# Prologue and steady-state reordering of the attention megakernel: double-buffered parts in DRAM, first query spread shared with the ScalarE queue, later loads and Pool work rearranged

A Trainium2 kernel in raw Bass, reviewed for correctness before it was run.

## The reference

~~~python
import numpy as np
import jax
import jax.numpy as jnp
def _softmax(x, axis=-1):
    return jax.nn.softmax(x, axis=axis)
def _gelu(x):
    return jax.nn.gelu(x, approximate=True)
def _silu(x):
    return jax.nn.silu(x)
def _sigmoid(x):
    return jax.nn.sigmoid(x)
def _layernorm(x, axis=-1, eps=1e-05):
    m = jnp.mean(x, axis=axis, keepdims=True)
    v = jnp.var(x, axis=axis, keepdims=True)
    return (x - m) / jnp.sqrt(v + eps)
def _scatter_add(tgt, idx, src, axis=0):
    return tgt.at[idx].add(src)
def _segment_sum(src, seg, n):
    return jax.ops.segment_sum(src, seg, n)
kernel_name = 'mk_seq_preln_d1_jaxref_r8_f6f91c'
def setup_inputs(seed: int=0):
    np.random.seed(seed)
    _w = jnp.asarray
    def _L0_attn_setup():
        import jax, jax.numpy as jnp
        import numpy as np
        NUM_HEAD = 16
        D_Q = 64
        D_KV = 64
        ROPE_BASE = 10000.0
        def _cos_sin(seq_len, dim):
            pos = jnp.arange(seq_len, dtype=jnp.float32)[:, None]
            ids = jnp.arange(dim // 2, dtype=jnp.float32)
            theta = ROPE_BASE ** (-2.0 * ids) / (dim // 2)
            r = pos * theta[None, :]
            return (jnp.cos(r), jnp.sin(r))
        def _rope(x, cos, sin):
            b, s, d = x.shape
            xv = x.reshape(b, s, d // 2, 2)
            x0, x1 = (xv[..., 0], xv[..., 1])
            out = jnp.stack([x0 * cos - x1 * sin, x1 * cos + x0 * sin], axis=-1)
            return out.reshape(b, s, d)
        key = jax.random.key(seed)
        ks = jax.random.split(key, 10)
        d_model, d_q, d_kv = (128, D_Q, D_KV)
        b, s = (2, 256)
        w = lambda k, i, o: jax.random.normal(k, (i, o), dtype=jnp.float32) * 0.02
        return {'x': jax.random.normal(ks[0], (b, s, d_model), dtype=jnp.float32), 'Wd_q_w': w(ks[1], d_model, d_q), 'Wd_q_b': jnp.zeros((d_q,), jnp.float32), 'Wu_q_w': w(ks[2], d_q, d_model), 'Wu_q_b': jnp.zeros((d_model,), jnp.float32), 'Wq_r_w': w(ks[3], d_q, d_model), 'Wq_r_b': jnp.zeros((d_model,), jnp.float32), 'Wk_r_w': w(ks[4], d_model, d_model), 'Wk_r_b': jnp.zeros((d_model,), jnp.float32), 'Wd_kv_w': w(ks[5], d_model, d_kv), 'Wd_kv_b': jnp.zeros((d_kv,), jnp.float32), 'Wu_k_w': w(ks[6], d_kv, d_model), 'Wu_k_b': jnp.zeros((d_model,), jnp.float32), 'Wu_v_w': w(ks[7], d_kv, d_model), 'Wu_v_b': jnp.zeros((d_model,), jnp.float32), 'Wo_w': w(ks[8], d_model, d_model), 'Wo_b': jnp.zeros((d_model,), jnp.float32)}
    _L0_attn_in = _L0_attn_setup()
    def _L0_ffn_setup():
        import jax, jax.numpy as jnp
        import numpy as np
        B, S, D_MODEL, D_FF, N_EXPERTS, TOP_K = (4, 128, 128, 512, 24, 2)
        key = jax.random.key(seed)
        ks = jax.random.split(key, 7)
        sd = 1.0 / np.sqrt(D_MODEL)
        sf = 1.0 / np.sqrt(D_FF)
        return {'x': jax.random.normal(ks[0], (B, S, D_MODEL), jnp.float32), 'gate_w': jax.random.uniform(ks[1], (D_MODEL, N_EXPERTS), jnp.float32, -sd, sd), 'gate_b': jax.random.uniform(ks[2], (N_EXPERTS,), jnp.float32, -sd, sd), 'w1': jax.random.uniform(ks[3], (N_EXPERTS, D_MODEL, D_FF), jnp.float32, -sd, sd), 'b1': jax.random.uniform(ks[4], (N_EXPERTS, D_FF), jnp.float32, -sd, sd), 'w2': jax.random.uniform(ks[5], (N_EXPERTS, D_FF, D_MODEL), jnp.float32, -sf, sf), 'b2': jax.random.uniform(ks[6], (N_EXPERTS, D_MODEL), jnp.float32, -sf, sf)}
    _L0_ffn_in = _L0_ffn_setup()
    _d = {'L0_attn_x': _L0_attn_in['x'], 'L0_attn_Wd_q_w': _L0_attn_in['Wd_q_w'], 'L0_attn_Wd_q_b': _L0_attn_in['Wd_q_b'], 'L0_attn_Wu_q_w': _L0_attn_in['Wu_q_w'], 'L0_attn_Wu_q_b': _L0_attn_in['Wu_q_b'], 'L0_attn_Wq_r_w': _L0_attn_in['Wq_r_w'], 'L0_attn_Wq_r_b': _L0_attn_in['Wq_r_b'], 'L0_attn_Wk_r_w': _L0_attn_in['Wk_r_w'], 'L0_attn_Wk_r_b': _L0_attn_in['Wk_r_b'], 'L0_attn_Wd_kv_w': _L0_attn_in['Wd_kv_w'], 'L0_attn_Wd_kv_b': _L0_attn_in['Wd_kv_b'], 'L0_attn_Wu_k_w': _L0_attn_in['Wu_k_w'], 'L0_attn_Wu_k_b': _L0_attn_in['Wu_k_b'], 'L0_attn_Wu_v_w': _L0_attn_in['Wu_v_w'], 'L0_attn_Wu_v_b': _L0_attn_in['Wu_v_b'], 'L0_attn_Wo_w': _L0_attn_in['Wo_w'], 'L0_attn_Wo_b': _L0_attn_in['Wo_b'], 'L0_ffn_gate_w': _L0_ffn_in['gate_w'], 'L0_ffn_gate_b': _L0_ffn_in['gate_b'], 'L0_ffn_w1': _L0_ffn_in['w1'], 'L0_ffn_b1': _L0_ffn_in['b1'], 'L0_ffn_w2': _L0_ffn_in['w2'], 'L0_ffn_b2': _L0_ffn_in['b2']}
    _x0 = _d['L0_attn_x']
    _d['L0_attn_x'] = jax.random.normal(jax.random.fold_in(jax.random.key(seed), 1), (16, 256, 128), dtype=_x0.dtype)
    del _x0
    return _d
def reference(L0_attn_x, L0_attn_Wd_q_w, L0_attn_Wd_q_b, L0_attn_Wu_q_w, L0_attn_Wu_q_b, L0_attn_Wq_r_w, L0_attn_Wq_r_b, L0_attn_Wk_r_w, L0_attn_Wk_r_b, L0_attn_Wd_kv_w, L0_attn_Wd_kv_b, L0_attn_Wu_k_w, L0_attn_Wu_k_b, L0_attn_Wu_v_w, L0_attn_Wu_v_b, L0_attn_Wo_w, L0_attn_Wo_b, L0_ffn_gate_w, L0_ffn_gate_b, L0_ffn_w1, L0_ffn_b1, L0_ffn_w2, L0_ffn_b2):
    def _L0_attn_ref(x, Wd_q_w, Wd_q_b, Wu_q_w, Wu_q_b, Wq_r_w, Wq_r_b, Wk_r_w, Wk_r_b, Wd_kv_w, Wd_kv_b, Wu_k_w, Wu_k_b, Wu_v_w, Wu_v_b, Wo_w, Wo_b):
        import jax, jax.numpy as jnp
        import numpy as np
        NUM_HEAD = 16
        D_Q = 64
        D_KV = 64
        ROPE_BASE = 10000.0
        def _cos_sin(seq_len, dim):
            pos = jnp.arange(seq_len, dtype=jnp.float32)[:, None]
            ids = jnp.arange(dim // 2, dtype=jnp.float32)
            theta = ROPE_BASE ** (-2.0 * ids) / (dim // 2)
            r = pos * theta[None, :]
            return (jnp.cos(r), jnp.sin(r))
        def _rope(x, cos, sin):
            b, s, d = x.shape
            xv = x.reshape(b, s, d // 2, 2)
            x0, x1 = (xv[..., 0], xv[..., 1])
            out = jnp.stack([x0 * cos - x1 * sin, x1 * cos + x0 * sin], axis=-1)
            return out.reshape(b, s, d)
        b, s, d_model = x.shape
        h = NUM_HEAD
        hd = d_model // h
        scale = jnp.sqrt(jnp.float32(h + D_KV + D_Q))
        def heads(t):
            return t.reshape(b, s, h, hd).transpose(0, 2, 1, 3)
        cos, sin = _cos_sin(s, d_model)
        ct_q = x @ Wd_q_w + Wd_q_b
        qt_c = heads(ct_q @ Wu_q_w + Wu_q_b)
        qt_r = heads(_rope(ct_q @ Wq_r_w + Wq_r_b, cos, sin))
        query = qt_c + qt_r
        ct_kv = x @ Wd_kv_w + Wd_kv_b
        kt_c = heads(ct_kv @ Wu_k_w + Wu_k_b)
        kt_r = heads(_rope(x @ Wk_r_w + Wk_r_b, cos, sin))
        key = kt_c + kt_r
        value = heads(ct_kv @ Wu_v_w + Wu_v_b)
        attn = jnp.einsum('bhqd,bhkd->bhqk', query, key) / scale
        attn = jax.nn.softmax(attn, axis=-1)
        out = jnp.einsum('bhqk,bhkd->bhqd', attn, value)
        out = out.transpose(0, 2, 1, 3).reshape(b, s, d_model)
        return out @ Wo_w + Wo_b
    def _L0_ffn_ref(x, gate_w, gate_b, w1, b1, w2, b2):
        import jax, jax.numpy as jnp
        import numpy as np
        B, S, D_MODEL, D_FF, N_EXPERTS, TOP_K = (4, 128, 128, 512, 24, 2)
        b, s, d = x.shape
        xt = x.reshape(-1, d)
        t = xt.shape[0]
        scores = xt @ gate_w + gate_b
        topv, topi = jax.lax.top_k(scores, TOP_K)
        gates = jax.nn.softmax(topv, axis=-1)
        cw = jnp.zeros((t, N_EXPERTS), x.dtype).at[jnp.arange(t)[:, None], topi].add(gates)
        out = jnp.zeros_like(xt)
        for e in range(N_EXPERTS):
            h = jax.nn.gelu(xt @ w1[e] + b1[e], approximate=False)
            y = h @ w2[e] + b2[e]
            out = out + cw[:, e:e + 1] * y
        return out.reshape(b, s, d)
    x = L0_attn_x
    x = x + _L0_attn_ref(_layernorm(x, axis=-1), L0_attn_Wd_q_w, L0_attn_Wd_q_b, L0_attn_Wu_q_w, L0_attn_Wu_q_b, L0_attn_Wq_r_w, L0_attn_Wq_r_b, L0_attn_Wk_r_w, L0_attn_Wk_r_b, L0_attn_Wd_kv_w, L0_attn_Wd_kv_b, L0_attn_Wu_k_w, L0_attn_Wu_k_b, L0_attn_Wu_v_w, L0_attn_Wu_v_b, L0_attn_Wo_w, L0_attn_Wo_b)
    x = x + _L0_ffn_ref(_layernorm(x, axis=-1), L0_ffn_gate_w, L0_ffn_gate_b, L0_ffn_w1, L0_ffn_b1, L0_ffn_w2, L0_ffn_b2)
    return x
_drawn_inputs = setup_inputs
def setup_inputs(seed=0):
    import zlib
    import numpy as np
    out = dict(_drawn_inputs(seed))
    spreads = {'L0_attn_Wd_q_b': (0.0, 0.8),
     'L0_attn_Wu_q_b': (0.0, 0.8),
     'L0_attn_Wq_r_b': (0.0, 0.8),
     'L0_attn_Wk_r_b': (0.0, 0.8),
     'L0_attn_Wd_kv_b': (0.0, 0.768),
     'L0_attn_Wu_k_b': (0.0, 0.8),
     'L0_attn_Wu_v_b': (0.0, 0.1),
     'L0_attn_Wo_b': (0.0, 0.1)}
    factors = {'L0_attn_Wd_q_w': 8.0,
     'L0_attn_Wu_q_w': 8.0,
     'L0_attn_Wq_r_w': 8.0,
     'L0_attn_Wk_r_w': 8.0,
     'L0_attn_Wd_kv_w': 8.0,
     'L0_attn_Wu_k_w': 8.0,
     'L0_attn_Wu_v_w': 6.039,
     'L0_ffn_b1': 4.377,
     'L0_ffn_b2': 3.14}
    for name, (base, spread) in spreads.items():
        noise = np.random.default_rng([zlib.crc32(name.encode()), seed]).standard_normal(out[name].shape)
        drawn = base * np.exp(spread * noise) if base else spread * noise
        out[name] = jnp.asarray(drawn.astype(out[name].dtype))
    for name, factor in factors.items():
        out[name] = (out[name] * factor).astype(out[name].dtype)
    return out
~~~

## The kernel before

This version passed the check below.

Parts that the change does not touch are left out, as marked.

~~~python
from contextlib import ExitStack
import numpy as np
import concourse.bass as bass
from concourse import mybir
F32 = mybir.dt.float32
BF16 = mybir.dt.bfloat16
U32 = mybir.dt.uint32
I32 = mybir.dt.int32
ALU = mybir.AluOpType
ACT = mybir.ActivationFunctionType
AX = mybir.AxisListType
P = 128
NB, S, D = 16, 256, 128
H, HD = 16, 8
DQ = 64
NE, DF, TOPK = 24, 512, 2
FC = DF // P
QT = S // P
T = NB * S
NT = T // P
NG = 4
NQ = H // NG
NP = 3
VW = 32
KR = NP * NP * HD
SCALE = float(H + 2 * DQ) ** -0.5
EPS = 1e-5
REG = T + P
ROWW = D + 4
TILES = (TOPK * T + NE * (P - 1)) // P
UNROLL, SLOTS = 8, 8
TILES = -(-TILES // UNROLL) * UNROLL
CHUNK = 4
PADR = 16
EARLY = 24
assert (NB - 4) * S * TOPK - NE * (P - 1) >= EARLY * P and EARLY % UNROLL == 0
FIRST_PLAN, TAKEN, PADDED, PLAN = 13, 16, 20, 35
C_ID = 0
C_COS = C_ID + P
C_SIN = C_COS + S
C_TRI = C_SIN + S
C_ONE = C_TRI + P
C_EXP = C_ONE + P
C_BASE = C_EXP + NE
C_PART = C_BASE + NE
C_PAD = C_PART + 1
C_OWN = C_PAD + 1
C_STEP = C_OWN + 2 * NE
C_LATE = C_STEP + 2
NCONST = C_LATE + 1
W_D = 0
W_B = W_D + P
W_KR = W_B + 8
W_U = W_KR + 2 * P
W_O = W_U + 5 * P
W_G = W_O + P
W_B1 = W_G + NE
NW = W_B1 + NE * FC
R_O, R_G = 0, P
NR = R_G + NE
# ... lines 61 to 93 left out
def build(nc, x_in, w_in, r_in, b2_in, w1_in, w2_in, c_in, rows_in, out):
    with ExitStack() as ctx:
        def sb(name, shape, dt=F32):
            return ctx.enter_context(nc.sbuf_tensor(name, shape, dt))
        def ps(name, shape):
            return ctx.enter_context(nc.psum_tensor(name, shape, F32))
        def sem(name):
            return ctx.enter_context(nc.semaphore(name))
        dispatched = nc.dram_tensor("dispatched", ((NE + 1) * REG, ROWW), F32, kind="Internal").ap()
        weighed_out = nc.dram_tensor("weighed_out", (2, P, S), F32, kind="Internal").ap()
        inverse_out = nc.dram_tensor("inverse_out", (H, S), F32, kind="Internal").ap()
        parts_out = nc.dram_tensor("parts_out", (2, NP, D * S), BF16, kind="Internal").ap()
        results = nc.dram_tensor("results", (TOPK * T, D), F32, kind="Internal").ap()
        x_all = sb("x_all", [P, NT, D])
        consts = sb("consts", [P, NCONST])
        wts = sb("wts", [P, NW])
        brow = sb("brow", [P, NR])
        w1 = sb("w1", [P, NE, DF + D])
        w2 = sb("w2", [P, NE, FC, D])
        rows = sb("rows", [P, NT, TOPK], U32)
        top_all = sb("top_all", [P, NT, TOPK])
# ... lines 115 to 201 left out
        IN_USE = 2 * H * S // DF
        SPREAD = 16 * (NP + 1)
        HALF = H // 2
# ... lines 205 to 241 left out
        final = [sem(f"final{i}") for i in range(2)]
        def wait(eng, s, value):
            if isinstance(value, int) and value <= 0:
                return
            eng.wait_ge(s, value)
        def known_count(eng, value):
            return value if isinstance(value, int) else eng.compute_val(value)
        def wait_apart(eng, s, value):
            if isinstance(value, int):
                wait(eng, s, value)
                return
            value = known_count(eng, value)
            eng.wait_ge(ld_c, 16)
            eng.wait_ge(s, value)
        def pipeline(eng, step):
            for b in range(4):
                step(b, b % 2)
# ... lines 259 to 261 left out
            for b in range(NB - 4, NB):
                step(b, b % 2)
        def tile_pipeline(eng, step):
            turns, early = TILES // UNROLL, EARLY // UNROLL + 1
            for n in range(early * UNROLL):
# ... lines 267 to 277 left out
        class Tile:
            def __init__(self, turn, k, ahead):
                self.n = turn * UNROLL + (k + ahead)
                self.round, self.slot = turn * (UNROLL // SLOTS) + (k + ahead) // SLOTS, (k + ahead) % SLOTS
                self.pair = self.slot % 2
                self.real = not isinstance(self.n, int) or 0 <= self.n < TILES
        def expert_of(eng, tile):
            return eng.value_load(table[0:1, 0, bass.ds(tile.n, 1)], min_val=0, max_val=NE - 1)
        class Held:
            def __init__(self, b):
                known = isinstance(b, int)
                self.attend, self.lead, self.project, self.prepare = (not known or b + i < NB for i in range(4))
                self.weigh, self.mix, self.route, self.send = (not known or 0 <= b - i < NB for i in (1, 2, 3, 4))
        def leading(b, s, q):
            return (b, s, q + 3) if q < 1 else (b + 1, 1 - s, q - 1)
        def turning(b, s, q):
            return (b, s, q + 2) if q < 2 else (b + 1, 1 - s, q - 2)
        def leads(held, q):
            return held.attend if q < 1 else held.lead
        def turns(held, q):
            return held.attend if q < 2 else held.lead
        block = ctx.enter_context(nc.Block())
        @block.sync
        def _(sp):
            xv = x_in.rearrange("p (t d) -> p t d", t=NT)
            sp.dma_start(x_all[:, 0:QT, :], xv[:, 0:QT, :]).then_inc(ld_x0, 16)
            sp.dma_start(consts[:, C_ID:C_ID + P], c_in[:, C_ID:C_ID + P]).then_inc(ld_id, 16)
            sp.dma_start(wts[:, W_D:W_KR], w_in[:, W_D:W_KR]).then_inc(ld_wd, 16)
            sp.dma_start(x_all[:, QT:2 * QT, :], xv[:, QT:2 * QT, :]).then_inc(ld_x1, 16)
            sp.dma_start(wts[:, W_KR:W_O], w_in[:, W_KR:W_O]).then_inc(ld_w, 16)
            sp.dma_start(consts[:, C_COS:C_TRI], c_in[:, C_COS:C_TRI]).then_inc(ld_t, 16)
            sp.dma_start(x_all[:, 2 * QT:4 * QT, :], xv[:, 2 * QT:4 * QT, :]).then_inc(ld_x2, 16)
            sp.dma_start(wts[:, W_O:NW], w_in[:, W_O:NW]).then_inc(ld_wo, 16)
            sp.dma_start(consts[:, C_TRI:NCONST], c_in[:, C_TRI:NCONST]).then_inc(ld_c, 16)
            sp.dma_start(brow[:, :], r_in.partition_broadcast(P)).then_inc(ld_r, 16)
            sp.dma_start(x_all[:, 4 * QT:NT, :], xv[:, 4 * QT:NT, :]).then_inc(ld_x, 16)
            sp.dma_start(rows[:, :, :], rows_in.rearrange("p (t k) -> p t k", t=NT)).then_inc(ld_x, 16)
            w1v = w1_in.rearrange("p (e f) -> p e f", e=NE)
            w2v = w2_in.rearrange("p (e c d) -> p e c d", e=NE, c=FC)
            def store_parts(m):
                done, read = known_count(sp, m + 1), known_count(sp, m * SPREAD)
                wait(sp, part3_done, done)
                for half in range(2):
                    wait(sp, spread_in[half], read)
                sp.dma_start(parts_out.rearrange("z i (p s) -> p (z i) s", s=S),
                             qkp[:, :, :, :].rearrange("p z i s -> p (z i) s")).then_inc(stored_parts, 16)
            def spread_rows(m, s, half):
                stores, scored = known_count(sp, (m + 1) * 16), known_count(sp, (m - 2) * H + (half + 1) * HALF)
                wait(sp, stored_parts, stores)
                wait(sp, s2_full, scored)
                q, k = parts_out[0], parts_out[1]
                w = NP * HD
                hs = slice(half * HALF, (half + 1) * HALF)
                fs = slice(half * HALF * S, (half + 1) * HALF * S)
                sp.dma_start(krows[s][0:KR, hs, :],
                             k.rearrange("i (d f) -> (i d) f", d=HD)[:, None, fs].broadcast_to([NP * HD, NP, HALF * S])
                             ).then_inc(spread_in[half], 16)
                for i in range(NP):
                    sp.dma_start(qrows[s][w * i:w * (i + 1), hs, :],
                                 q.rearrange("i (d f) -> d i f", d=HD)[:, :, fs]).then_inc(spread_in[half], 16)
            def add_maxima(m, s, j):
                turned = known_count(sp, m * NQ + (j + 1))
                wait(sp, mt_done, turned)
                sp.dma_start(qrows[s][KR:KR + NP, NG * j:NG * j + NG, :], mrow[j % 2][:, :]).then_inc(max_in[j], 16)
            def store_weighed(b):
                done, read = known_count(sp, b + 1), known_count(sp, b * 16)
                wait(sp, pv_done, done)
                wait(sp, nums_in, read)
                wait(sp, few_in, read)
                sp.dma_start(weighed_out.rearrange("r p s -> p r s"), weighed_sb[:, :, :]).then_inc(weighed_st, 16)
            def weighed_rows():
                return weighed_out.rearrange("r (c i x) s -> (r c i) (x s)", c=NG, i=2)
            def load_few(b):
                stores, stored_inv = known_count(sp, (b + 1) * 16), known_count(sp, b * 16)
                wait(sp, weighed_st, stores)
                wait(sp, inv_out, stored_inv)
                sp.dma_start(few[:, :], weighed_rows()[:, 0:S].rearrange("n (k w) -> n k w", k=HD)).then_inc(few_in, 16)
            def store_inverse(b):
                done, read = known_count(sp, b + 1), known_count(sp, b * 16)
                wait(sp, inv_st, done)
                wait(sp, sums_in, read)
                sp.dma_start(inverse_out.rearrange("n (k w) -> n k w", k=HD), few[:, :]).then_inc(inv_out, 16)
            def load_weighed(b):
                stores, used = known_count(sp, (b + 1) * 16), known_count(sp, b)
                wait(sp, weighed_st, stores)
                wait(sp, wo_full, used)
                sp.dma_start(outT[:, :], weighed_rows()[:, S:(HD + 1) * S]).then_inc(nums_in, 16)
                wait(sp, inv_out, stores)
                wait(sp, norm_st, used)
                sp.dma_start(sums[:, :], inverse_out[:, None, :].broadcast_to([H, HD, S])).then_inc(sums_in, 16)
            def step(b, s):
                held = Held(b)
                known = isinstance(b, int)
                if held.lead and not (known and b == 0):
                    spread_rows(b + 1, 1 - s, 1)
                if held.weigh:
                    store_weighed(b - 1)
                if known and b == NB - 1:
                    second_weights(0, 4, b * H)
                    second_weights(4, 8, b * H)
                if held.attend:
                    add_maxima(*turning(b, s, 0))
                if held.weigh:
                    load_few(b - 1)
                if held.project and not (known and b < 2):
                    e = (b - 2) * (NE // (NB - 4))
                    sp.dma_start(w1[:, bass.ds(e, NE // (NB - 4)), 0:DF], w1v[:, bass.ds(e, NE // (NB - 4)), :]).then_inc(ld_w1, 16)
                if known and b < 2:
                    e = slice(b * NE // 2, (b + 1) * NE // 2)
                    sp.dma_start(w1[:, e, DF:DF + D], b2_in.partition_broadcast(P).rearrange("p (e d) -> p e d", e=NE)[:, e, :]
                                 ).then_inc(ld_b2, 16)
                if known and NB - 4 <= b < NB:
                    n = (NE - IN_USE) // 4
                    e = IN_USE + n * (b - (NB - 4))
                    sp.dma_start(w2[:, e:e + n, :, :], w2v[:, e:e + n, :, :]).then_inc(ld_w2, 16)
                if held.attend:
                    add_maxima(*turning(b, s, 1))
                if held.weigh:
                    store_inverse(b - 1)
                if held.project:
                    store_parts(b + 2)
                if held.lead:
                    add_maxima(*turning(b, s, 2))
                if held.project:
                    spread_rows(b + 2, s, 0)
                if known and b == NB - 1:
                    second_weights(8, 10, NB * H - HALF)
                    second_weights(12, 14, NB * H - HALF)
                if held.lead:
                    add_maxima(*turning(b, s, 3))
                if held.weigh:
                    load_weighed(b - 1)
            def second_weights(first, last, scored):
                sp.wait_ge(s2_full, scored)
                sp.dma_start(w2[:, first:last, :, :], w2v[:, first:last, :, :]).then_inc(ld_w2, 16)
            def load_last(b):
                sp.wait_ge(weighed_st, (b + 1) * 16)
                sp.wait_ge(norm_st, b)
                sp.dma_start(sums[:, :], weighed_rows()[:, None, 0:S].broadcast_to([H, HD, S])).then_inc(sums_in, 16)
                sp.wait_ge(wo_full, b)
                sp.dma_start(outT[:, :], weighed_rows()[:, S:(HD + 1) * S]).then_inc(nums_in, 16)
            store_parts(0)
            sp.wait_ge(neg_st, 2)
            for half in range(2):
                spread_rows(0, 0, half)
            store_parts(1)
            add_maxima(0, 0, 0)
            sp.wait_ge(neg_st, 4)
            spread_rows(1, 1, 0)
            add_maxima(0, 0, 1)
            spread_rows(1, 1, 1)
            pipeline(sp, step)
            sp.wait_ge(table_done, 1)
            def finish_attention(n):
                if n == 1:
                    second_weights(10, 12, NB * H)
                    second_weights(14, 16, NB * H)
                elif n == 2:
                    store_weighed(NB - 1)
# ... lines 437 to 443 left out
            def step(turn, k):
                t = Tile(turn, k, 0)
                if not t.real:
                    return
                if isinstance(t.n, int):
                    finish_attention(t.n)
                first = sp.value_load(table[0:1, 1, bass.ds(t.n, 1)], min_val=0, max_val=NE * REG)
# ... lines 451 to 465 left out
        def _(pe):
            def pass1(m, s, h):
                if h % HALF == 0:
                    wait(pe, spread_in[h // HALF], (m + 1) * SPREAD)
                wait(pe, max_done, m * H + (h - 1))
                for t in range(QT):
# ... lines 472 to 481 left out
            def pass2(b, s, h):
# ... lines 483 to 485 left out
                for t in range(QT):
                    mm = nc.tensor.matmul(s2[h % 2][:, t, :], krows[s][0:KR + NP, h, t * P:(t + 1) * P],
                                          qrows[s][0:KR + NP, h, :], start=True, stop=True)
                mm.then_inc(s2_full, 1)
            def weigh(b, s, j, t):
                r, i = divmod(j, 2)
                if j == 0 and t == 0:
                    wait(pe, v_done, b + 1)
                    wait(pe, pv_done, b)
                wait(pe, exp_done, b * H + NG * (j + 1))
                for c in range(NG):
                    mm = nc.tensor.matmul(pv[VW * c:VW * (c + 1), r, :], vm[s][:, t, (r * NG + c) * 2 + i, :],
                                          pr[j % 2][:, c, t, :],
                                          start=(i == 0 and t == 0), stop=(i == 1 and t == QT - 1), skip_group_check=True)
                mm.then_inc(pv_full, 2)
            def out_bias():
                pe.wait_ge(vst_done, 2)
                nc.tensor.matmul(pb[:, 0:D], sums[:, 0:D], wts[:, W_O:W_O + P], start=True, stop=True).then_inc(obias_full, 1)
            def x_turned(b, bank):
                wait(pe, xn_done, b + 1)
                if not isinstance(b, int) or b > 1:
                    wait(pe, vst_done, b)
                for t in range(QT):
                    mm = nc.tensor.transpose(bank[:, t * P:(t + 1) * P], xn[:, t, :], ident)
                mm.then_inc(xT_full, 1)
            def compress(b, bank):
                wait(pe, xT_done, b + 1)
                nc.tensor.matmul(bank[:, 0:S], wts[:, W_D:W_D + P], xnT[:, :], start=True, stop=True).then_inc(ct_full, 1)
            def rotary(b, turned, full, bank):
                wq = W_U + (1 + turned) * P
                wk = W_KR + turned * P
                nc.tensor.matmul(bank[:, 0:S], wts[:, wq:wq + P], ct[:, :], start=True, stop=True)
                nc.tensor.matmul(bank[:, S:2 * S], wts[:, wk:wk + P], xnT[:, :], start=True, stop=True).then_inc(full, 1)
            def keys(turned, bank):
                wk = W_KR + turned * P
                nc.tensor.matmul(bank[:, S:2 * S], wts[:, wk:wk + P], xnT[:, :], start=True, stop=True)
            def queries(turned, full, bank):
                wq = W_U + (1 + turned) * P
                nc.tensor.matmul(bank[:, 0:S], wts[:, wq:wq + P], ct[:, :], start=True, stop=True).then_inc(full, 1)
            def keep_warm(n):
                for _ in range(n):
                    nc.tensor.matmul(pv[:, 0, :], one16[:, :], one16[:, None, :].broadcast_to([P, S // P, P]), start=True, stop=True)
            def plain(b, bank):
                nc.tensor.matmul(bank[:, 0:S], wts[:, W_U:W_U + P], ct[:, :], start=True, stop=True)
                nc.tensor.matmul(bank[:, S:2 * S], wts[:, W_U + 3 * P:W_U + 4 * P], ct[:, :], start=True, stop=True).then_inc(qk_full, 1)
            def values(b, bank):
                for t in range(QT):
# ... lines 533 to 554 left out
            def rank(b):
                wait(pe, chosen_done, b + 1)
                wait(pe, x2_done, min(b + 2, NB) if isinstance(b, int) else b + 2)
                w = QT * NE
                nc.tensor.matmul(pa[:, 0:w], tri16[:, :], chosen[:, :, :].rearrange("p t e -> p (t e)"),
# ... lines 560 to 570 left out
            def step(b, s):
                held = Held(b)
                for h in range(H):
# ... lines 574 to 608 left out
                        elif h == 12:
                            x2_turned(b - 2, s)
                        elif h == 14:
                            gate(b - 2)
                    if held.route and h == 8:
                        rank(b - 3)
                    if isinstance(b, int) and b == NB - 1 and h == 14:
                        turn_plan(FIRST_PLAN, mturn, mt_done, NB * NQ)
            pe.wait_ge(set_v, 1)
            keep_warm(18)
            pe.wait_ge(ld_id, 16)
            x_turned(0, pb)
            keep_warm(3)
            pe.wait_ge(ld_wd, 16)
            compress(0, pb)
            pe.wait_ge(ld_w, 16)
            keys(0, lead_banks[0])
            keys(1, lead_banks[1])
            pe.wait_ge(ct_done, 1)
            queries(0, r1_full, lead_banks[0])
            queries(1, r2_full, lead_banks[1])
            plain(0, lead_banks[2])
            x_turned(1, pm)
            values(0, pb)
            keep_warm(3)
            compress(1, pm)
            keys(0, next_banks[0])
            keys(1, next_banks[1])
            pe.wait_ge(ct_done, 2)
            queries(0, r1_full, next_banks[0])
            queries(1, r2_full, next_banks[1])
            pe.wait_ge(r1_done, 1)
            plain(1, next_banks[2])
            values(1, pm)
            pe.wait_ge(ld_wo, 16)
            pe.wait_ge(bias_st, 5)
            pe.wait_ge(vst_done, 1)
            out_bias()
            keep_warm(14)
            pe.wait_ge(obias_st, 1)
            x_turned(2, pb)
            keep_warm(4)
            compress(2, pb)
            keep_warm(4)
            pe.wait_ge(ct_done, 3)
            rotary(2, 0, r1_full, pb)
# ... lines 655 to 657 left out
            for h in range(NG):
                pass1(0, 0, h)
                keep_warm(3)
            for j in range(2):
                for g in range(NG):
                    pass1(0, 0, NG * (j + 1) + g)
                    keep_warm(3)
                turn_max(0, 0, j)
            pe.wait_ge(qk_done, 2)
            pipeline(pe, step)
            last, s = NB - 1, (NB - 1) % 2
            for t in range(QT):
                weigh(last, s, NQ - 1, t)
            project_out(last - 1)
            pe.wait_ge(table_done, 1)
# ... lines 673 to 725 left out
        def _(act):
# ... lines 727 to 739 left out
            def first_part(b):
                wait(act, qk_done, b + 1)
                wait(act, stored_parts, b * 16)
                nc.scalar.copy(qkp[:, :, 0, :], qk[:, :].rearrange("p (z s) -> p z s", z=2)).then_inc(part1_done, 1)
            def second_part(b):
# ... lines 745 to 749 left out
            def take_ct(b, bank):
                wait(act, ct_full, b + 1)
                nc.scalar.activation(ct[:, :], bank[:, 0:S], ACT.Identity, bias=wts[:, W_B:W_B + 1]).then_inc(ct_done, 1)
            def take_weighted(b):
                wait(act, pv_full, (b + 1) * H)
                wait(act, weighed_st, b * 16)
                nc.scalar.copy(weighed_sb[:, :, :], pv[:, :, :]).then_inc(pv_done, 1)
            def take_values(b, bank):
                wait(act, v_full, b + 1)
                wait(act, v_done, b)
                nc.scalar.copy(vst[:, :, :], bank[:, 0:S].rearrange("p (t d) -> p t d", t=QT)).then_inc(vst_done, 1)
            def normalise_x(b, t):
                act.wait_ge(shift1_st, 2 * (b // 3) if isinstance(b, int) else 10)
                wait_apart(act, xT_full, b)
                last = nc.scalar.activation(xn[:, t, :], x_all[:, bass.ds(b * QT + t, 1), :].rearrange("p o d -> p (o d)"),
# ... lines 765 to 779 left out
            def step(b, s):
                held = Held(b)
                for h in range(H):
# ... lines 783 to 788 left out
                    if held.prepare:
# ... lines 790 to 793 left out
                        elif h == 10:
                            take_ct(b + 3, pb)
                    if held.project:
                        if h == 5:
                            first_part(b + 2)
                        elif h == 6:
                            take_values(b + 2, pb)
                        elif h == 8:
                            second_part(b + 2)
                    if held.weigh and h == 2:
                        take_weighted(b - 1)
                    if held.mix:
# ... lines 806 to 811 left out
            take_xT(0, pb)
            act.wait_ge(ld_wd, 16)
            take_ct(0, pb)
            act.wait_ge(v_full, 1)
            take_xT(1, pm)
            take_values(0, pb)
            first_part(0)
            take_ct(1, pm)
            second_part(0)
            first_part(1)
            take_values(1, pm)
            second_part(1)
            take_xT(2, pb)
            take_ct(2, pb)
            act.wait_ge(ld_wo, 16)
            take_maxima(0, 0)
            take_maxima(0, 1)
            pipeline(act, step)
            last, s = NB - 1, (NB - 1) % 2
            take_weighted(last)
            act.wait_ge(ld_c, 16)
            nc.scalar.activation(warm[:, :], consts[:, C_ONE:C_ONE + 1], ACT.Gelu)
            act.wait_ge(table_done, 1)
            def finish_attention(n):
# ... lines 836 to 872 left out
        def _(dve):
            def maximum(m, s, j, g):
# ... lines 875 to 878 left out
                nc.vector.tensor_reduce(mx[j % 2][:, :, g], s1[h % 2][:, :, :], AX.X, ALU.max).then_inc(max_done, 1)
            def stats_x(first, last):
                for t in range(first, last):
                    nc.vector.bn_stats(st1[:, t, :], x_all[:, t, :]).then_inc(ln1_st, 1)
                dve.wait_ge(ln1_st, first + last)
                for t in range(first, last):
                    nc.vector.bn_aggr(mv1[:, t, :], st1[:, t, :]).then_inc(ln1_st, 1)
            def normalise_x(b):
                dve.wait_ge(rstd1_st, 2 * (b + 1))
                wait(dve, xT_full, b)
                for t in range(QT):
# ... lines 890 to 893 left out
            def take_rotary(b, full, turn, col, done, free, bank):
# ... lines 895 to 898 left out
                nc.vector.tensor_tensor(turn.rearrange("p (i s) -> p i s", i=2), bank[:, :].rearrange("p (i s) -> p i s", i=2),
                                        consts[:, None, col:col + S].broadcast_to([P, 2, S]), ALU.mult).then_inc(done, 1)
            def take_qk(b, bank):
                wait(dve, qk_full, b + 1)
# ... lines 903 to 944 left out
            TOP = 7
# ... lines 946 to 961 left out
            def mark(b):
                wait(dve, top_st, b * TOP + 6)
                nc.vector.tensor_tensor(oh[:, :, :], argf[:, :, :].rearrange("p t k -> p (t k)")[:, :, None].broadcast_to([P, QT * TOPK, NE]),
                                        consts[:, None, C_EXP:C_EXP + NE].broadcast_to([P, QT * TOPK, NE]), ALU.is_equal).then_inc(top_st, 1)
            def mark_tokens(b):
                wait(dve, top_st, (b + 1) * TOP)
# ... lines 968 to 970 left out
            POS = 3
# ... lines 972 to 1093 left out
                            place(b - 3, 1 - s)
            nc.vector.memset(one16[:, :], 1.0).then_inc(set_v, 1)
            nc.vector.memset(vm[0][:, :, :, :], 0.0).then_inc(set_v, 1)
            nc.vector.memset(vm[1][:, :, :, :], 0.0).then_inc(set_v, 1)
            nc.vector.memset(pay[0][:, :, :, D:ROWW], 0.0).then_inc(set_v, 1)
            nc.vector.memset(taken[:, NE:NE + 1], 0.0).then_inc(set_v, 1)
            nc.vector.memset(pay[1][:, :, :, D:ROWW], 0.0).then_inc(set_v, 1)
            dve.wait_ge(ld_x0, 16)
            stats_x(0, QT)
            dve.wait_ge(ld_x1, 16)
            stats_x(QT, 2 * QT)
            dve.wait_ge(set_v, 3)
            for i in range(2):
                nc.vector.memset(own_columns(i, 0, 1), 1.0).then_inc(set_v, 1)
            normalise_x(0)
            dve.wait_ge(ld_wd, 16)
            dve.wait_ge(ld_t, 16)
            for i in range(2):
                c = W_B + 1 + 3 * i
                nc.vector.tensor_scalar(biasqk[:, i, :], consts[:, C_COS:C_COS + S], wts[:, c + 1:c + 2], wts[:, c:c + 1],
                                        ALU.mult, ALU.add).then_inc(bias_st, 1)
            dve.wait_ge(bias_st, 2)
            for i in range(2):
                c = W_B + 1 + 3 * i
                nc.vector.scalar_tensor_tensor(biasqk[:, i, :], consts[:, C_SIN:C_SIN + S], wts[:, c + 2:c + 3],
                                               biasqk[:, i, :], ALU.mult, ALU.add).then_inc(bias_st, 1)
            nc.vector.tensor_copy(sums[:, 0:D], wts[:, W_B + 7:W_B + 8].broadcast_to([P, D])).then_inc(bias_st, 1)
            normalise_x(1)
            take_rotary(0, r1_full, turn1, C_COS, r1_done, True, lead_banks[0])
            take_rotary(0, r2_full, turn2, C_SIN, r2_done, False, lead_banks[1])
            mix(0, lead_banks[2])
            dve.wait_ge(ld_x2, 16)
            stats_x(2 * QT, 3 * QT)
            leave(0)
            take_rotary(1, r1_full, turn1, C_COS, r1_done, True, next_banks[0])
            third_part(0)
            take_rotary(1, r2_full, turn2, C_SIN, r2_done, False, next_banks[1])
            mix(1, next_banks[2])
            stats_x(3 * QT, 4 * QT)
            dve.wait_ge(ld_r, 16)
            dve.wait_ge(obias_full, 1)
            nc.vector.tensor_tensor(brow[:, R_O:R_O + D], pb[:, 0:D], brow[:, R_O:R_O + D], ALU.add).then_inc(obias_st, 1)
            leave(1)
            normalise_x(2)
            third_part(1)
            dve.wait_ge(ld_c, 16)
            nc.vector.tensor_copy(tri16[:, :], consts[:, C_TRI:C_TRI + P]).then_inc(set_v, 1)
            nc.vector.tensor_copy(rk[1][:, QT, :], consts[:, C_BASE:C_BASE + NE]).then_inc(rank_done, 1)
            for g in range(NG):
                maximum(0, 0, 0, g)
            take_rotary(2, r1_full, turn1, C_COS, r1_done, True, pb)
            dve.wait_ge(ld_x, 32)
            for j in range(1, NQ - 1):
# ... lines 1147 to 1159 left out
            def invert_part(b, i):
                dve.wait_ge(sums_in, (b + 1) * 16)
                half = sums[:, i * S // 2:(i + 1) * S // 2]
                nc.vector.reciprocal(half, half).then_inc(inv_all, 1)
            def late_counts(n):
                after = rk[s][:, QT, :]
# ... lines 1166 to 1300 left out
        def _(pool):
# ... lines 1302 to 1314 left out
            def deviation_x(first, last, before, shifted):
# ... lines 1316 to 1319 left out
                nc.gpsimd.tensor_tensor(shift1[:, first:last], mv1[:, first:last, 0], powers[:, 2, 0:last - first], ALU.mult).then_inc(shift1_st, 1)
                pool.wait_ge(rstd1_st, before + 2)
                pool.wait_ge(shift1_st, shifted + 1)
                nc.gpsimd.tensor_tensor(shift1[:, first:last], shift1[:, first:last], rstd1[:, first:last], ALU.mult).then_inc(shift1_st, 1)
            def split_maxima(m, j):
                x, xp, n = mx[j % 2][:, :, :], mxp[j % 2], m * NQ + j
                wait_apart(pool, max_done, m * H + NG * (j + 1))
# ... lines 1327 to 1333 left out
            def leave(b):
                wait(pool, part1_done, b + 1)
                wait(pool, part3_done, b)
                nc.gpsimd.tensor_tensor(rest[:, :].rearrange("p (z s) -> p z s", z=2), qk[:, :].rearrange("p (z s) -> p z s", z=2),
                                        qkp[:, :, 0, :], ALU.subtract).then_inc(rest_done, 1)
            def add_out_bias(b):
                wait_apart(pool, xn_done, b + 1)
                xs = x_all[:, bass.ds(b * QT, QT), :]
# ... lines 1342 to 1354 left out
            def give_values(b, s):
                wait_apart(pool, vst_done, b + 1)
                wait_apart(pool, pv_full, (b - 1) * H)
                nc.gpsimd.tensor_copy(own_columns(s, 1, HD),
# ... lines 1359 to 1371 left out
            def send_padding():
# ... lines 1373 to 1375 left out
                for i in range(2):
                    nc.gpsimd.indirect_dma_start(
                        windows, bass.IndirectOffsetOnAxis(ap=pad_rows[:, i:i + 1], axis=0),
                        padt.rearrange("p k w -> p (k w)"), None).then_inc(pads_out, 16)
            def make_padding():
# ... lines 1381 to 1384 left out
                nc.gpsimd.tensor_copy(padt[:, :, D].bitcast(U32),
                                      consts[:, C_PAD:C_PAD + 1].broadcast_to([P, PADR])).then_inc(pad_st, 1)
            def step(b, s):
                held = Held(b)
                if held.attend:
                    split_maxima(*turning(b, s, 0)[::2])
                if held.project:
                    sum_turns(b + 2)
                if held.lead:
                    give_values(b + 1, 1 - s)
                if held.send:
                    send(b - 4, s, 1)
                if held.attend:
                    split_maxima(*turning(b, s, 1)[::2])
                if held.project:
                    leave(b + 2)
                if held.mix:
                    deviation_rows(b - 2)
                if held.lead:
                    split_maxima(*turning(b, s, 2)[::2])
                if held.project:
                    third_part(b + 2)
                    add_out_bias(b + 2)
                if isinstance(b, int) and b < 4:
                    deviation_x((4 + 3 * b) * QT, (7 + 3 * b) * QT, 8 + 2 * b, 2 + 2 * b)
                if held.lead:
                    split_maxima(*turning(b, s, 3)[::2])
                if held.route:
                    send(b - 3, 1 - s, 0)
                if held.prepare:
                    add_biases(b + 3)
                if isinstance(b, int) and b == NB - 1:
                    make_padding()
            def minus_one(i, half):
                hs = slice(half * HALF, (half + 1) * HALF)
                nc.gpsimd.memset(spread[64:96, i, 1, hs, :].rearrange("p h s -> p (h s)"), -1.0).then_inc(neg_st, 1)
            nc.gpsimd.memset(powers[:, 0, :], -0.5).then_inc(set_p, 1)
            nc.gpsimd.memset(powers[:, 1, :], EPS).then_inc(set_p, 1)
            nc.gpsimd.memset(powers[:, 2, :], -1.0).then_inc(set_p, 1)
            pool.wait_ge(set_p, 3)
            minus_one(0, 0)
            pool.wait_ge(neg_st, 1)
            deviation_x(0, QT, 0, None)
            deviation_x(QT, 2 * QT, 2, None)
            pool.wait_ge(rstd1_st, 4)
            minus_one(0, 1)
            pool.wait_ge(neg_st, 2)
            pool.wait_ge(bias_st, 4)
            add_biases(0)
            pool.wait_ge(turn_st, 1)
            minus_one(1, 0)
            pool.wait_ge(neg_st, 3)
            deviation_x(2 * QT, 3 * QT, 4, None)
            add_biases(1)
            pool.wait_ge(set_v, 8)
            give_values(0, 0)
            pool.wait_ge(v_done, 1)
            minus_one(1, 1)
            pool.wait_ge(neg_st, 4)
            deviation_x(3 * QT, 4 * QT, 6, 0)
            pool.wait_ge(obias_st, 1)
            for m in range(2):
                add_out_bias(m)
            split_maxima(0, 0)
            add_biases(2)
            split_maxima(0, 1)
            pool.wait_ge(ld_x, 32)
            pipeline(pool, step)
# ... lines 1453 to 1487 left out
def kernel(**inputs):
# ... lines 1489 to 1514 left out
    aps = [nc.dram_tensor("in_" + k, v.shape, mybir.dt.from_np(v.dtype), kind="ExternalInput").ap() for k, v in arrays.items()]
    out = nc.dram_tensor("out", (P, NT * D), F32, kind="ExternalOutput").ap()
# ... lines 1517 to 1521 left out
~~~

## The change

The change shortens the start-up of the attention pipeline. `parts_out` gets one buffer per batch parity, so that storing batch 1's bf16 parts need not wait for batch 0's spread to be read back. The first batch's query rows are spread from the ScalarE DMA queue while SyncE spreads the keys, and loads, statistics and memsets are placed closer to where they are needed. In the steady state, `load_weighed` and `add_out_bias` move earlier in each step.

~~~diff
--- before.py
+++ after.py
@@ -101,9 +101,9 @@
             return ctx.enter_context(nc.semaphore(name))
         dispatched = nc.dram_tensor("dispatched", ((NE + 1) * REG, ROWW), F32, kind="Internal").ap()
         weighed_out = nc.dram_tensor("weighed_out", (2, P, S), F32, kind="Internal").ap()
         inverse_out = nc.dram_tensor("inverse_out", (H, S), F32, kind="Internal").ap()
-        parts_out = nc.dram_tensor("parts_out", (2, NP, D * S), BF16, kind="Internal").ap()
+        parts_out = nc.dram_tensor("parts_out", (2, 2, NP, D * S), BF16, kind="Internal").ap()
         results = nc.dram_tensor("results", (TOPK * T, D), F32, kind="Internal").ap()
         x_all = sb("x_all", [P, NT, D])
         consts = sb("consts", [P, NCONST])
         wts = sb("wts", [P, NW])
@@ -295,47 +295,53 @@
         def leads(held, q):
             return held.attend if q < 1 else held.lead
         def turns(held, q):
             return held.attend if q < 2 else held.lead
+        def spread_queries(eng, s, half):
+            w = NP * HD
+            hs = slice(half * HALF, (half + 1) * HALF)
+            fs = slice(half * HALF * S, (half + 1) * HALF * S)
+            for i in range(NP):
+                eng.dma_start(qrows[s][w * i:w * (i + 1), hs, :],
+                              parts_out[s, 0].rearrange("i (d f) -> d i f", d=HD)[:, :, fs]).then_inc(spread_in[half], 16)
         block = ctx.enter_context(nc.Block())
         @block.sync
         def _(sp):
             xv = x_in.rearrange("p (t d) -> p t d", t=NT)
             sp.dma_start(x_all[:, 0:QT, :], xv[:, 0:QT, :]).then_inc(ld_x0, 16)
             sp.dma_start(consts[:, C_ID:C_ID + P], c_in[:, C_ID:C_ID + P]).then_inc(ld_id, 16)
             sp.dma_start(wts[:, W_D:W_KR], w_in[:, W_D:W_KR]).then_inc(ld_wd, 16)
+            sp.dma_start(consts[:, C_COS:C_TRI], c_in[:, C_COS:C_TRI]).then_inc(ld_t, 16)
+            sp.dma_start(wts[:, W_KR:W_O], w_in[:, W_KR:W_O]).then_inc(ld_w, 16)
             sp.dma_start(x_all[:, QT:2 * QT, :], xv[:, QT:2 * QT, :]).then_inc(ld_x1, 16)
-            sp.dma_start(wts[:, W_KR:W_O], w_in[:, W_KR:W_O]).then_inc(ld_w, 16)
-            sp.dma_start(consts[:, C_COS:C_TRI], c_in[:, C_COS:C_TRI]).then_inc(ld_t, 16)
             sp.dma_start(x_all[:, 2 * QT:4 * QT, :], xv[:, 2 * QT:4 * QT, :]).then_inc(ld_x2, 16)
             sp.dma_start(wts[:, W_O:NW], w_in[:, W_O:NW]).then_inc(ld_wo, 16)
             sp.dma_start(consts[:, C_TRI:NCONST], c_in[:, C_TRI:NCONST]).then_inc(ld_c, 16)
             sp.dma_start(brow[:, :], r_in.partition_broadcast(P)).then_inc(ld_r, 16)
             sp.dma_start(x_all[:, 4 * QT:NT, :], xv[:, 4 * QT:NT, :]).then_inc(ld_x, 16)
             sp.dma_start(rows[:, :, :], rows_in.rearrange("p (t k) -> p t k", t=NT)).then_inc(ld_x, 16)
             w1v = w1_in.rearrange("p (e f) -> p e f", e=NE)
             w2v = w2_in.rearrange("p (e c d) -> p e c d", e=NE, c=FC)
-            def store_parts(m):
+            def store_parts(m, s):
                 done, read = known_count(sp, m + 1), known_count(sp, m * SPREAD)
                 wait(sp, part3_done, done)
-                for half in range(2):
-                    wait(sp, spread_in[half], read)
-                sp.dma_start(parts_out.rearrange("z i (p s) -> p (z i) s", s=S),
+                if not isinstance(m, int) or m > 1:
+                    for half in range(2):
+                        wait(sp, spread_in[half], read)
+                sp.dma_start(parts_out[s].rearrange("z i (p s) -> p (z i) s", s=S),
                              qkp[:, :, :, :].rearrange("p z i s -> p (z i) s")).then_inc(stored_parts, 16)
             def spread_rows(m, s, half):
                 stores, scored = known_count(sp, (m + 1) * 16), known_count(sp, (m - 2) * H + (half + 1) * HALF)
                 wait(sp, stored_parts, stores)
                 wait(sp, s2_full, scored)
-                q, k = parts_out[0], parts_out[1]
-                w = NP * HD
+                k = parts_out[s, 1]
                 hs = slice(half * HALF, (half + 1) * HALF)
                 fs = slice(half * HALF * S, (half + 1) * HALF * S)
                 sp.dma_start(krows[s][0:KR, hs, :],
                              k.rearrange("i (d f) -> (i d) f", d=HD)[:, None, fs].broadcast_to([NP * HD, NP, HALF * S])
                              ).then_inc(spread_in[half], 16)
-                for i in range(NP):
-                    sp.dma_start(qrows[s][w * i:w * (i + 1), hs, :],
-                                 q.rearrange("i (d f) -> d i f", d=HD)[:, :, fs]).then_inc(spread_in[half], 16)
+                if not isinstance(m, int) or m > 0:
+                    spread_queries(sp, s, half)
             def add_maxima(m, s, j):
                 turned = known_count(sp, m * NQ + (j + 1))
                 wait(sp, mt_done, turned)
                 sp.dma_start(qrows[s][KR:KR + NP, NG * j:NG * j + NG, :], mrow[j % 2][:, :]).then_inc(max_in[j], 16)
@@ -394,20 +400,20 @@
                     add_maxima(*turning(b, s, 1))
                 if held.weigh:
                     store_inverse(b - 1)
                 if held.project:
-                    store_parts(b + 2)
+                    store_parts(b + 2, s)
                 if held.lead:
                     add_maxima(*turning(b, s, 2))
-                if held.project:
-                    spread_rows(b + 2, s, 0)
+                if held.weigh:
+                    load_weighed(b - 1)
                 if known and b == NB - 1:
                     second_weights(8, 10, NB * H - HALF)
                     second_weights(12, 14, NB * H - HALF)
+                if held.project:
+                    spread_rows(b + 2, s, 0)
                 if held.lead:
                     add_maxima(*turning(b, s, 3))
-                if held.weigh:
-                    load_weighed(b - 1)
             def second_weights(first, last, scored):
                 sp.wait_ge(s2_full, scored)
                 sp.dma_start(w2[:, first:last, :, :], w2v[:, first:last, :, :]).then_inc(ld_w2, 16)
             def load_last(b):
@@ -415,16 +421,16 @@
                 sp.wait_ge(norm_st, b)
                 sp.dma_start(sums[:, :], weighed_rows()[:, None, 0:S].broadcast_to([H, HD, S])).then_inc(sums_in, 16)
                 sp.wait_ge(wo_full, b)
                 sp.dma_start(outT[:, :], weighed_rows()[:, S:(HD + 1) * S]).then_inc(nums_in, 16)
-            store_parts(0)
+            store_parts(0, 0)
             sp.wait_ge(neg_st, 2)
             for half in range(2):
                 spread_rows(0, 0, half)
-            store_parts(1)
-            add_maxima(0, 0, 0)
+            store_parts(1, 1)
             sp.wait_ge(neg_st, 4)
             spread_rows(1, 1, 0)
+            add_maxima(0, 0, 0)
             add_maxima(0, 0, 1)
             spread_rows(1, 1, 1)
             pipeline(sp, step)
             sp.wait_ge(table_done, 1)
@@ -498,9 +504,9 @@
                                           pr[j % 2][:, c, t, :],
                                           start=(i == 0 and t == 0), stop=(i == 1 and t == QT - 1), skip_group_check=True)
                 mm.then_inc(pv_full, 2)
             def out_bias():
-                pe.wait_ge(vst_done, 2)
+                pe.wait_ge(vst_done, 1)
                 nc.tensor.matmul(pb[:, 0:D], sums[:, 0:D], wts[:, W_O:W_O + P], start=True, stop=True).then_inc(obias_full, 1)
             def x_turned(b, bank):
                 wait(pe, xn_done, b + 1)
                 if not isinstance(b, int) or b > 1:
@@ -614,9 +620,9 @@
                         rank(b - 3)
                     if isinstance(b, int) and b == NB - 1 and h == 14:
                         turn_plan(FIRST_PLAN, mturn, mt_done, NB * NQ)
             pe.wait_ge(set_v, 1)
-            keep_warm(18)
+            keep_warm(20)
             pe.wait_ge(ld_id, 16)
             x_turned(0, pb)
             keep_warm(3)
             pe.wait_ge(ld_wd, 16)
@@ -641,9 +647,8 @@
             plain(1, next_banks[2])
             values(1, pm)
             pe.wait_ge(ld_wo, 16)
             pe.wait_ge(bias_st, 5)
-            pe.wait_ge(vst_done, 1)
             out_bias()
             keep_warm(14)
             pe.wait_ge(obias_st, 1)
             x_turned(2, pb)
@@ -817,10 +822,14 @@
             take_values(0, pb)
             first_part(0)
             take_ct(1, pm)
             second_part(0)
+            take_values(1, pm)
+            act.wait_ge(stored_parts, 16)
+            act.wait_ge(neg_st, 2)
+            spread_queries(act, 0, 0)
             first_part(1)
-            take_values(1, pm)
+            spread_queries(act, 0, 1)
             second_part(1)
             take_xT(2, pb)
             take_ct(2, pb)
             act.wait_ge(ld_wo, 16)
@@ -1099,10 +1108,8 @@
             nc.vector.memset(taken[:, NE:NE + 1], 0.0).then_inc(set_v, 1)
             nc.vector.memset(pay[1][:, :, :, D:ROWW], 0.0).then_inc(set_v, 1)
             dve.wait_ge(ld_x0, 16)
             stats_x(0, QT)
-            dve.wait_ge(ld_x1, 16)
-            stats_x(QT, 2 * QT)
             dve.wait_ge(set_v, 3)
             for i in range(2):
                 nc.vector.memset(own_columns(i, 0, 1), 1.0).then_inc(set_v, 1)
             normalise_x(0)
@@ -1117,8 +1124,10 @@
                 c = W_B + 1 + 3 * i
                 nc.vector.scalar_tensor_tensor(biasqk[:, i, :], consts[:, C_SIN:C_SIN + S], wts[:, c + 2:c + 3],
                                                biasqk[:, i, :], ALU.mult, ALU.add).then_inc(bias_st, 1)
             nc.vector.tensor_copy(sums[:, 0:D], wts[:, W_B + 7:W_B + 8].broadcast_to([P, D])).then_inc(bias_st, 1)
+            dve.wait_ge(ld_x1, 16)
+            stats_x(QT, 2 * QT)
             normalise_x(1)
             take_rotary(0, r1_full, turn1, C_COS, r1_done, True, lead_banks[0])
             take_rotary(0, r2_full, turn2, C_SIN, r2_done, False, lead_banks[1])
             mix(0, lead_banks[2])
@@ -1132,10 +1141,10 @@
             stats_x(3 * QT, 4 * QT)
             dve.wait_ge(ld_r, 16)
             dve.wait_ge(obias_full, 1)
             nc.vector.tensor_tensor(brow[:, R_O:R_O + D], pb[:, 0:D], brow[:, R_O:R_O + D], ALU.add).then_inc(obias_st, 1)
+            normalise_x(2)
             leave(1)
-            normalise_x(2)
             third_part(1)
             dve.wait_ge(ld_c, 16)
             nc.vector.tensor_copy(tri16[:, :], consts[:, C_TRI:C_TRI + P]).then_inc(set_v, 1)
             nc.vector.tensor_copy(rk[1][:, QT, :], consts[:, C_BASE:C_BASE + NE]).then_inc(rank_done, 1)
@@ -1397,15 +1406,15 @@
                 if held.attend:
                     split_maxima(*turning(b, s, 1)[::2])
                 if held.project:
                     leave(b + 2)
+                    add_out_bias(b + 2)
+                if held.lead:
+                    split_maxima(*turning(b, s, 2)[::2])
                 if held.mix:
                     deviation_rows(b - 2)
-                if held.lead:
-                    split_maxima(*turning(b, s, 2)[::2])
                 if held.project:
                     third_part(b + 2)
-                    add_out_bias(b + 2)
                 if isinstance(b, int) and b < 4:
                     deviation_x((4 + 3 * b) * QT, (7 + 3 * b) * QT, 8 + 2 * b, 2 + 2 * b)
                 if held.lead:
                     split_maxima(*turning(b, s, 3)[::2])
@@ -1425,21 +1434,19 @@
             minus_one(0, 0)
             pool.wait_ge(neg_st, 1)
             deviation_x(0, QT, 0, None)
             deviation_x(QT, 2 * QT, 2, None)
-            pool.wait_ge(rstd1_st, 4)
-            minus_one(0, 1)
-            pool.wait_ge(neg_st, 2)
             pool.wait_ge(bias_st, 4)
             add_biases(0)
             pool.wait_ge(turn_st, 1)
-            minus_one(1, 0)
-            pool.wait_ge(neg_st, 3)
+            minus_one(0, 1)
+            pool.wait_ge(neg_st, 2)
             deviation_x(2 * QT, 3 * QT, 4, None)
             add_biases(1)
             pool.wait_ge(set_v, 8)
             give_values(0, 0)
             pool.wait_ge(v_done, 1)
+            minus_one(1, 0)
             minus_one(1, 1)
             pool.wait_ge(neg_st, 4)
             deviation_x(3 * QT, 4 * QT, 6, 0)
             pool.wait_ge(obias_st, 1)
~~~

## The check

The check is the build for the chip, then a run in the instruction-level simulator with its race detector on. The run must end, and the outputs must be finite and agree with the reference within bounds. The ways it can end:

A. it passes
B. a data race: two accesses to the same memory (SBUF, PSUM or DRAM) that nothing orders, a PSUM bank conflict among them
C. a semaphore race: a wait that different increments can meet, or an increment or clear that is not ordered with a wait and can change what the wait sees
D. deadlock or hang: instructions wait on each other for ever, whether the build finds the cycle, the simulator stops, or the run times out
E. NaN or inf turns up in an output or on the way
F. wrong values: finite, but they differ from the reference by more than the check allows
G. a read of memory that was never written or still holds another tile's data, or an access out of bounds
H. the build refuses the kernel: no space, an operand or instruction that the hardware rules do not allow, or a check of the builder such as low-precision accumulation
I. the chip stops the program with an error

## The review, before the run

**`spread_in[0]`, batch 0 against batch 1 (least trusted).** `SPREAD` is 16*(3+1) = 64 per batch and half. PE enters batch 0 with `wait(pe, spread_in[h // HALF], (m + 1) * SPREAD)`, that is 64.

The increments meant for it are 16 from SP's `krows[0]` DMA and 3*16 from the three `spread_queries(act, 0, 0)` DMAs. Batch 1 adds another 64 to the same semaphore in `spread_rows(1, 1, 0)`.

Before, two fences kept the batches apart:
- `store_parts(1)` waited for `spread_in[half]` at 64.
- `add_maxima(0, 0, 0)` stood ahead of `spread_rows(1, 1, 0)`. Its `mt_done` comes after PE's pass1 of the first heads.

Both are gone. `if not isinstance(m, int) or m > 1:` skips the wait for m = 1, and `add_maxima(0, 0, 0)` now follows `spread_rows(1, 1, 0)`.

What still precedes batch 1's spread:
- `stored_parts` at 32 leads back to `part3_done` at 2, then to `second_part(1)`. ACT has issued its query DMAs by then, but nothing waits for them to land.
- `neg_st` at 4 comes from Pool memsets and has no link to `spread_in`.
- The `s2_full` count is (1-2)*16+8, which is negative, so that wait is skipped.

So 16 (k0) + 16 (k1) + 32 (two of q1) can reach 64 while q0 is in flight. PE would then read `qrows[0]` too early. The Trainium skill's DMA page says that DMAs are not ordered across engines or queues, and that two DMAs in flight on one semaphore can fill each other's count. Typical timing hides this, but no line closes it.

**`spread_in[1]`.** `spread_rows(1, 1, 1)` follows `add_maxima(0, 0, 1)`, which needs `mt_done` at 2. That follows `turn_max(0, 0, 1)`, after pass1 of heads 8 to 11, which waited for 64. Ordered.

**Later batches.** `store_parts(b + 2, s)` still waits for both halves at (b+2)*64 before the next spread. b = 0 gives m = 2, so the wait is kept at 128.

**`parts_out`.** Parity is right everywhere: `store_parts(b + 2, s)`, `spread_rows(b + 1, 1 - s, 1)`, `spread_rows(b + 2, s, 0)`. Each buffer is reused only after its reads have landed. ACT reads `parts_out[0, 0]` after `stored_parts` at 16.

**`qkp`.** `first_part(1)` keeps its `stored_parts` wait.

**`krows` memsets.** SP waits for `neg_st` 2 and then 4. Dropping the wait between `minus_one(1, 0)` and `minus_one(1, 1)` is harmless, since 4 needs all four increments.

**`pb` and `out_bias`.** The last reader of `pb` before it is `take_values(0, pb)`, so `vst_done` at 1 suffices. `x_turned(2, pb)` still waits for `vst_done` 2 and `obias_st` 1.

**ACT prologue.** `take_values(1, pm)` needs `v_full` 2 and `v_done` 1. The visible code shows neither waiting for `first_part(1)`, so there is no cycle.

**DVE prologue.** `ln1_st` counts stay 4, then a wait at 6. `normalise_x(1)` gets `rstd1_st` 4 from Pool after the moved stats. The dropped Pool wait at 4 stood ahead of `minus_one(0, 1)`, which now follows `add_biases(0)` and `pool.wait_ge(turn_st, 1)`.

**`normalise_x(2)` before `leave(1)`.** It waits on `rstd1_st` 6 and `xT_full` 2, neither of which needs `leave(1)`.

**`load_weighed` earlier on SP.** It waits for `wo_full` and `norm_st` of batch b-2. The DMAs now behind it feed step b+1, so no cycle appears.

**Pool step.** `deviation_rows(b - 2)` now waits behind `split_maxima` of the next batch's first group. If VectorE needed those rows before head 7's maxima, it would hang. `x2_turned` at head 12 suggests room, but the VectorE step is not shown. `add_out_bias` keeps its `xn_done` guard.

**Shapes, numerics, initialisation.** The query access patterns are unchanged apart from the slice `parts_out[s, 0]`, plain HWDGE copies are legal from ACT, and arithmetic is untouched.

Chances: A 0.13, B 0.07, C 0.71, D 0.05, E 0.01, F 0.01, G 0.01, H 0.01, I 0.00.

Forecast: C

## The result

The version failed with a semaphore race.

~~~text
SemaphoreRace: SP (I-75) increments semaphore 146:spread_in0 from 64 to 80 and is not ordered after PE (I-1479)'s wait for it >= 64, which can be met by SP (I-68) (incremented it to 16), Activation (I-5871) (incremented it to 32), Activation (I-5872) (incremented it to 48), Activation (I-5873) (incremented it to 64) and also by Activation (I-5871) (incremented it to 32), Activation (I-5872) (incremented it to 48), Activation (I-5873) (incremented it to 64) and this update: on hardware the wait may pass after either.
~~~

## The repair

A later version passed the same check. Against the failing version:

~~~diff
--- before.py
+++ after.py
@@ -422,21 +422,23 @@
                 sp.dma_start(sums[:, :], weighed_rows()[:, None, 0:S].broadcast_to([H, HD, S])).then_inc(sums_in, 16)
                 sp.wait_ge(wo_full, b)
                 sp.dma_start(outT[:, :], weighed_rows()[:, S:(HD + 1) * S]).then_inc(nums_in, 16)
             store_parts(0, 0)
             sp.wait_ge(neg_st, 2)
             for half in range(2):
                 spread_rows(0, 0, half)
             store_parts(1, 1)
             sp.wait_ge(neg_st, 4)
+            sp.wait_ge(spread_in[0], SPREAD)
             spread_rows(1, 1, 0)
             add_maxima(0, 0, 0)
             add_maxima(0, 0, 1)
+            sp.wait_ge(spread_in[1], SPREAD)
             spread_rows(1, 1, 1)
             pipeline(sp, step)
             sp.wait_ge(table_done, 1)
             def finish_attention(n):
                 if n == 1:
                     second_weights(10, 12, NB * H)
                     second_weights(14, 16, NB * H)
                 elif n == 2:
                     store_weighed(NB - 1)
~~~

## Which parts matter

Each of these was run through the same check:

- only the part of the repair at lines 431 to 431 (from `spread_rows(1, 1, 0)`) of the failing version: passed the check
- only the part of the repair at lines 434 to 434 (from `spread_rows(1, 1, 1)`) of the failing version: failed with a semaphore race, as before

## Why

The fault is on `spread_in[0]`, which batch 0 and batch 1 share. Each batch is meant to add `SPREAD = 16 * (NP + 1)` = 64 per half: 16 for the key rows and 3*16 for the query rows. PE's first head of batch 0 runs `wait(pe, spread_in[h // HALF], (m + 1) * SPREAD)` with m = 0 and h = 0, so it waits for 64. That value names a count, not a batch.

Before the change, two things kept batch 1's increments away from that wait. `store_parts(1)` made SP wait for both halves at 64, so all four of batch 0's DMAs for each half had landed before SP went on. `add_maxima(0, 0, 0)` also stood ahead of `spread_rows(1, 1, 0)`, and its `mt_done` wait follows PE's early pass1 heads.

The change removed both. `if not isinstance(m, int) or m > 1:` skips the wait for m = 1, which is correct for `parts_out` now that it has a buffer per parity. That wait had also been guarding the semaphore. `add_maxima(0, 0, 0)` moved behind `spread_rows(1, 1, 0)`.

None of what remains in front of `spread_rows(1, 1, 0)` closes the gap:
- `stored_parts` at 32 goes back through `part3_done` at 2 to ACT's work on batch 1. That work comes after ACT issued the half-0 query DMAs, but issuing is not landing.
- `neg_st` at 4 counts Pool memsets.
- The `s2_full` value is (1-2)*16+8 = -8, so `wait` returns at once.

The tool's arithmetic follows. The intended set is I-68, the batch 0 key DMA (16), then the three ACT query DMAs I-5871 to I-5873 (32, 48, 64). The other set is the same three ACT DMAs (48) plus I-75, the next SP increment, which is batch 1's key DMA. That also makes 64, with batch 0's key DMA left out of the set. In the order the tool followed, I-75 took the count from 64 to 80, and nothing orders it after PE's wait.

The repair that matters is `sp.wait_ge(spread_in[0], SPREAD)` ahead of `spread_rows(1, 1, 0)`. SP issues no batch 1 increment on this semaphore until batch 0's four have fully landed, so only those four can meet PE's wait. Run alone, it passed. This cures the fault rather than silencing the checker. `store_parts(1, 1)` still goes out before that wait, so storing batch 1's parts still need not wait for batch 0's spread.

`sp.wait_ge(spread_in[1], SPREAD)` is not needed for the check: alone it left the same race, and without it the check passed. The code agrees. `spread_rows(1, 1, 1)` follows `add_maxima(0, 0, 1)`, which waits for `mt_done` at 2. That comes after pass1 of head 8, where PE waits for `spread_in[1]` at 64. The body of `turn_max`, which links the two, is left out above, but the run without the second wait supports this.

The repair leaves the reordered loads, statistics, memsets, `load_weighed` and Pool steps alone, and `out_bias` too, and the version passed with them. The three Activation increments in the message are the query DMAs that the change moved to ACT. Whether the race would also appear with all of them on SP is not run. Putting `add_maxima(0, 0, 0)` back ahead of `spread_rows(1, 1, 0)` might also restore the order; not run.

## On a chip

It could do harm on a chip: PE's wait could pass while part of batch 0's query rows is still in flight, and batch 0's scores could then be computed from stale SBUF. This rests on the Trainium skill's "DMA: Bandwidth & Descriptors", which reports that two DMAs in flight on one semaphore can fill each other's count and that completion is not in issue order. How often it would happen is not shown.

## The review in hindsight

The review named the cause and chose the right letter. The deciding step was to ask what else the removed `spread_in` wait in `store_parts(1)` and the earlier place of `add_maxima(0, 0, 0)` had been ordering, and then to test every remaining wait before `spread_rows(1, 1, 0)`. It noticed that the `s2_full` value is negative, and that `part3_done` proves only that ACT issued its query DMAs.

It also called the other half right: "`spread_in[1]`" is "Ordered", which the passing run without the second wait bears out.

One limit is in its example, "16 (k0) + 16 (k1) + 32 (two of q1) can reach 64 while q0 is in flight." That sum is possible, but the tool named a different one: the three ACT query DMAs plus batch 1's key DMA, with batch 0's key DMA left out of the set. The review spoke only of `qrows[0]` being read early.

## What to carry to other kernels

When a buffer is doubled and the wait that guarded its reuse is dropped, check what else that wait ordered, above all a completion semaphore that successive batches share. For each wait on such a counter, list every increment that can have arrived by the time it passes, and see whether a set other than the intended one reaches the value. A chain that shows an earlier DMA was issued does not show that it landed: check whether the earlier batch's full count is waited for before the next batch's DMAs are issued on the same semaphore, or whether each in-flight batch has its own semaphore.
